# A change to a kernel

A Trainium2 kernel in raw Bass. Each change is traced through the code before it is run; then its result is given, and at the end why.

## The inputs

From the reference program:

~~~python
kernel_name = 'mk_prb_d2_jaxref_r8_3d2618'
~~~

The reference program's inputs, by name, type and shape:

~~~text
L0_attn_x: float32 [16, 512, 128]
L0_attn_wq_w: float32 [128, 128]
L0_attn_wk_w: float32 [128, 128]
L0_attn_wv_w: float32 [128, 128]
L0_attn_q_norm_w: float32 [128]
L0_attn_k_norm_w: float32 [128]
L0_attn_alpha_w: float32 [1, 8192]
L0_attn_theta_w: float32 [1, 8192]
L0_attn_eta_w: float32 [1, 8192]
L0_attn_mem_w0: float32 [256, 128]
L0_attn_mem_w1: float32 [128, 256]
L0_attn_mem_ln_w: float32 [128]
L0_ffn_conv_w: float32 [128, 128, 3]
L0_ffn_conv_b: float32 [128]
L0_ffn_wqkv: float32 [384, 128]
L0_ffn_bqkv: float32 [384]
L0_ffn_wo: float32 [128, 128]
L0_ffn_bo: float32 [128]
L0_ffn_ln1_g: float32 [128]
L0_ffn_ln1_b: float32 [128]
L0_ffn_gate_w: float32 [128, 8]
L0_ffn_gate_b: float32 [8]
L0_ffn_w1: float32 [8, 128, 512]
L0_ffn_b1: float32 [8, 512]
L0_ffn_w2: float32 [8, 512, 128]
L0_ffn_b2: float32 [8, 128]
L0_ffn_ln2_g: float32 [128]
L0_ffn_ln2_b: float32 [128]
L1_attn_Wqkv_w: float32 [384, 128]
L1_attn_Wqkv_b: float32 [384]
L1_attn_conv_w: float32 [128, 128, 3]
L1_attn_conv_b: float32 [128]
L1_attn_out_w: float32 [128, 128]
L1_attn_out_b: float32 [128]
L1_ffn_gate_weight: float32 [32, 128]
L1_ffn_gate_up_proj: float32 [32, 192, 128]
L1_ffn_down_proj: float32 [32, 128, 96]
~~~

## The kernel

This version passes the check below. Parts that the changes do not touch are left out, as marked.

~~~python
from contextlib import ExitStack
from dataclasses import dataclass
import concourse.bass as bass
from concourse import mybir
F32 = mybir.dt.float32
BF16 = mybir.dt.bfloat16
I32 = mybir.dt.int32
ACT = mybir.ActivationFunctionType
ALU = mybir.AluOpType
X = mybir.AxisListType.X
P = 128
D = 128
NB = 16
# ... lines 14 to 16 left out
N = NB * S
# ... lines 18 to 21 left out
H = 16
DH = 8
# ... lines 24 to 30 left out
CAP = 128
ROWS = N + CAP
HALF = P // 2
# ... lines 34 to 49 left out
PLACE = {name: (part, sum(w for _, w in columns[:n]), width)
         for part, columns in COLUMNS.items() for n, (name, width) in enumerate(columns)}
WIDTH = {part: sum(w for _, w in columns) for part, columns in COLUMNS.items()}
class Semaphores(ExitStack):
    def __init__(self):
        super().__init__()
        self.made = []
    def enter_context(self, semaphore):
        self.made.append(super().enter_context(semaphore))
        return self.made[-1]
    def clear(self, sp):
        for sem in self.made:
            sp.sem_clear(sem)
class Signal:
    def __init__(self, ctx, nc, name, per=1, first=0, unit=1):
        self.sem = ctx.enter_context(nc.semaphore(name))
# ... lines 66 to 68 left out
class Own:
    column = None
    def __init__(self, ctx, nc, name, engine, per, first=0):
        self.sem = ctx.enter_context(nc.semaphore(name))
# ... lines 73 to 75 left out
    def done(self, instruction):
        self.k += 1
        instruction.then_inc(self.sem, 1)
        self.engine.wait_ge(self.sem, self.i * self.per + (self.first + self.k))
# ... lines 80 to 85 left out
    for _ in range(3):
# ... lines 87 to 120 left out
class OwnSteps:
    def __init__(self, ctx, nc, name, engine):
        self.sem = ctx.enter_context(nc.semaphore(name))
        self.engine, self.k = engine, 0
    def done(self, instruction):
        self.k += 1
        instruction.then_inc(self.sem, 1)
        self.engine.wait_ge(self.sem, self.k)
    def hold(self, nc):
        nc.vector.memset(Own.column, 0.0)
def learn(nc, ctx0, K, ps, bank, x, xnt_d, mem, memw1t, consts, load_consts, load_layer0):
    with ExitStack() as ctx:
        def sb(name, shape, dt=F32):
            return ctx.enter_context(nc.sbuf_tensor("m_" + name, shape, dt))
# ... lines 135 to 143 left out
        xt = sb("xt", [P, CT * P])
# ... lines 145 to 189 left out
        x_loaded = [sig(f"x_loaded{i}", per=2, unit=16) for i in range(2)]
# ... lines 191 to 273 left out
        with nc.Block() as block:
            @block.sync
            def _(sp):
                def load(n):
                    for b in range(2):
                        sp.dma_start(xin[n % 2][b * CHUNK:(b + 1) * CHUNK, :, :],
                                     x.rearrange("(t b) s d -> b s t d", b=2)[b, n * CHUNK:(n + 1) * CHUNK, :, :]
                                     ).then_inc(x_loaded[n % 2].sem, 16)
                def store(n, h):
                    sp.wait_ge(xt_copied.sem, xt_copied.at(n, h + 1))
                    sp.dma_start(xnt_d.rearrange("(b d) s -> d b s", d=D)[:, h * CT:(h + 1) * CT, n * CHUNK:(n + 1) * CHUNK],
                                 xt[:, h * HW:(h + 1) * HW].rearrange("p (b s) -> p b s", s=CHUNK)).then_inc(xt_stored.sem, 16)
# ... lines 286 to 298 left out
            def _(pe):
# ... lines 300 to 464 left out
            def _(act):
# ... lines 466 to 474 left out
                def copy_xt(n, h):
# ... lines 476 to 479 left out
                    nc.scalar.activation(xt[:, h * HW:(h + 1) * HW], bank[4 + h], ACT.Copy).then_inc(xt_copied.sem, 1)
# ... lines 481 to 517 left out
                def gate_tanh(n):
# ... lines 519 to 522 left out
                    nc.scalar.activation(tg[:, CT:GATES], logits_ps(n)[:, CT:GATES], ACT.Tanh, scale=0.5 / NB).then_inc(tg_ready.sem, 1)
# ... lines 524 to 533 left out
                def less_two(s, h):
                    act.wait_ge(h_ready.sem, h_ready.at(s, h + 1))
                    nc.scalar.activation(dz[:, part(h), :], hid[:, part(h), :], ACT.Copy, bias=-2.0).then_inc(less_ready.sem, 1)
# ... lines 537 to 632 left out
            def _(pool):
# ... lines 634 to 695 left out
            def _(dve):
                own = OwnSteps(ctx0, nc, "m_own", dve)
                def sums(n):
                    dve.wait_ge(x_loaded[n % 2].sem, x_loaded[n % 2].at(n // 2, 2))
# ... lines 700 to 833 left out
class Ring:
    def __init__(self, ctx, nc, name, banks):
        self.ready = ctx.enter_context(nc.semaphore(name + "_ready"))
        self.free = ctx.enter_context(nc.semaphore(name + "_free"))
# ... lines 838 to 841 left out
    def bank(self, *job):
        return self.banks[self.index[job] % len(self.banks)]
    def count(self, *job):
        return self.index[job] + 1
    def room(self, *job):
        return max(0, self.index[job] + 1 - len(self.banks))
class Attention:
    def __init__(self, ctx, csem, nc, K, ps, bank, name, causal, turns, n_keys, side="left"):
        def sb(n, shape, dt=F32):
            return ctx.enter_context(nc.sbuf_tensor(f"{name}_{n}", shape, dt, side=side))
        def sig(n):
            return csem.enter_context(nc.semaphore(f"{name}_{n}"))
        self.nc, self.K, self.bank, self.causal, self.turns = nc, K, bank, causal, turns
        self.name, self.n_keys, self.ahead = name, n_keys, side == "right"
        self.m = Ring(csem, nc, name + "_m", [ps[:, 0:2, :], ps[:, 2:4, :]])
        self.s = Ring(csem, nc, name + "_s", [bank[4], bank[5], bank[6]])
        self.acc = bank[7]
        self.qk = sb("qk", [P, 2, S])
# ... lines 860 to 872 left out
        self.fresh = []
# ... lines 874 to 881 left out
        self.rows_cleared = sig("rows_cleared")
# ... lines 883 to 887 left out
    def late(self, ctx):
        def sb(n, shape, dt=F32):
            return ctx.enter_context(self.nc.sbuf_tensor(f"{self.name}_{n}", shape, dt))
        self.v += [sb(f"v{n}", [P, T, GAP + H * 32]) for n in range(1, self.n_keys)]
        self.maxima = [sb(f"maxima{n}", [P, groups * HG * T]) for n, groups in enumerate((EARLY, G - EARLY))]
        self.shift = [sb(f"shift{n}", [groups * HG * T, 2, P], BF16) for n, groups in enumerate((EARLY, G - EARLY))]
# ... lines 894 to 907 left out
    def cleared(self, p):
        return sum(turn <= p for turn, _, _ in self.fresh)
    def prepared(self, p):
        return sum((kind == "keys") + 1 if self.causal else 2 * (kind == "keys") for turn, kind, _ in self.fresh if turn == p)
    def together(self, s):
        return self.causal and s % T >= T // 2
# ... lines 914 to 926 left out
    def plan(self, more_m, more_s, turns):
        for p in turns:
            for s in range(SLOTS):
                if self.has(p):
                    for j in self.heads(s, 0):
                        self.s.add("exp", p, s, j)
                jobs = [("shift", *job) for job in self.moved(p, s)] + [("context", *job) for job in self.ended(p, s)] + more_m(p, s)
                maxima = [("max", p + 1, s, u) for u in self.units(s)] if self.has(p + 1) else []
                for job in maxima[0:1] + jobs + maxima[1:]:
                    self.m.add(*job)
                if s == WHOLE and self.has(p - 1):
                    self.s.add("whole", p - 1)
                for job in more_s(p, s):
                    self.s.add(*job)
                if self.has(p) and 1 in self.units(s):
                    for j in self.heads(s, 1):
                        self.s.add("exp", p, s, j)
    def pool_setup(self, pool):
        nc = self.nc
        nc.gpsimd.memset(self.one[:, :], 1.0).then_inc(self.tables_ready, 1)
        if self.causal:
            nc.gpsimd.memset(self.cover[:, :, :, :], 0.0).then_inc(self.covers_ready, 1)
            pool.wait_ge(self.covers_ready, 1)
            nc.gpsimd.memset(self.cover[:, 0, :, 0:HALF], 1.0)
            nc.gpsimd.memset(self.cover[:, 1, :, HALF:P], COVER).then_inc(self.covers_ready, 1)
            pool.wait_ge(self.covers_ready, 2)
            own_tile = self.K("tiles", 0, T)[0:P // PITCH, :].unsqueeze(2).broadcast_to([P // PITCH, T, P])
            shift_row = self.K("tiles", T, 1)[0:P // PITCH, :].unsqueeze(2).broadcast_to([P // PITCH, T, P])
            nc.gpsimd.tensor_tensor(self.covers[:, 1], self.cover[:, 1], own_tile, ALU.mult).then_inc(self.covers_ready, 1)
            nc.gpsimd.tensor_tensor(self.covers[:, 0], self.cover[:, 0], own_tile, ALU.mult).then_inc(self.covers_ready, 1)
            pool.wait_ge(self.covers_ready, 3)
            nc.gpsimd.tensor_tensor(self.covers[:, 1], self.covers[:, 1], shift_row, ALU.add).then_inc(self.covers_ready, 1)
# ... lines 959 to 963 left out
    def pool_value(self, pool, n):
        nc, v = self.nc, self.v[n]
# ... lines 966 to 974 stand in the diff
        part = [x[:, 0:n, :] for x in self.part]
# ... lines 976 to 983 stand in the diff
        pool.wait_ge(self.parted, 4 * p + 2)
        nc.gpsimd.tensor_copy(part[1], rest).then_inc(self.parted, 1)
        pool.wait_ge(self.parted, 4 * p + 3)
        nc.gpsimd.tensor_tensor(part[2], rest, part[1], ALU.subtract).then_inc(self.parted, 1)
    def sync_fresh(self, sp, p):
        for n, (turn, kind, x) in enumerate(self.fresh):
            if turn != p:
                continue
            sp.wait_ge(self.rows_cleared, n + 1)
            if self.causal:
                sp.wait_ge(self.covers_ready, 5)
                cover = self.covers[:, int(kind == "keys")].rearrange("r t p -> r (t p)")
                sp.dma_start(x[PARTS::PITCH, :, :], cover.unsqueeze(1).broadcast_to([P // PITCH, H // 2, S])).then_inc(self.fresh_loaded[p], 16)
            if kind == "keys":
                sp.wait_ge(self.tables_ready, 1)
                for w in range(int(self.causal), 2):
                    sp.dma_start(x[SHIFT + w::HALF, :, :], self.one[0:2, :].unsqueeze(1).broadcast_to([2, H // 2, S])
                                 ).then_inc(self.fresh_loaded[p], 16)
# ... lines 1002 to 1005 left out
    def sync_rows(self, sp, p):
        self.sync_fresh(sp, p)
        self.sync_parts(sp, p)
    def sync_parts(self, sp, p):
        sp.wait_ge(self.parted, 4 * p + 4)
        for r in range(PARTS):
            self.query_row(sp, p, r)
            if self.turns[p].first and (p or self.ahead):
                self.key_row(sp, p, r)
    def sync_shift(self, sp, p, n):
        groups = slice(0, 2 * EARLY) if n == 0 else slice(2 * EARLY, 2 * G)
        if p < BUFFERS and self.causal:
# ... lines 1018 to 1022 left out
    def tensor_maxima(self, pe, p, s, u):
        nc, (g, t) = self.nc, divmod(s, T)
        if s == 0 and u == 0:
# ... lines 1026 to 1028 left out
            if p == 0 and self.causal:
                pe.wait_ge(self.tables_ready, 2)
        if self.causal:
            t = T - 1 - t
        w = (t + 1) * P if self.causal else S
        out, qa, ka = self.m.bank("max", p, s, u), self.queries(p), self.keys(p)
        pe.wait_ge(self.m.free, self.m.room("max", p, s, u))
        for k in range(2) if self.together(s) else (0,):
            hh, k0 = 2 * g + u + k, k * w
            for half in range(2):
                rows = slice(half * HALF, half * HALF + SHIFT)
                last = nc.tensor.matmul(out[:, half, k0:k0 + w], qa[rows, hh, t * P:(t + 1) * P], ka[rows, hh, 0:w], start=True, stop=not self.causal)
            if self.causal:
                for n in range(2):
                    for half in range(2):
                        rows = slice(half * HALF, (half + 1) * HALF)
                        k1 = k0 + t * P + n * HALF
                        last = nc.tensor.matmul(out[:, half, k1:k1 + HALF], self.pick[n][rows, :], self.qmask[rows, :], start=False, stop=n == 1)
# ... lines 1047 to 1052 left out
    def tensor_scores(self, pe, p, s, u):
# ... lines 1054 to 1056 left out
        q0 = t * P if self.causal else 0
# ... lines 1058 to 1079 left out
    def tensor_values(self, pe, p, s):
        nc, (g, t) = self.nc, divmod(s, T)
        pe.wait_ge(self.s.free, self.s.count("exp", p, s, self.heads(s, self.units(s)[-1])[-1]))
        if s == 0:
            pe.wait_ge(self.m.free, self.m.count("v", self.turns[p].batch))
        pair, odd = divmod(g, 2)
        if t == 0 and odd == 0:
            pe.wait_ge(self.c_copied, p * PAIRS + pair)
        q0 = t * P if self.causal else 0
        for j in range(HG):
            column = GAP + (pair * 2 * HG + 2 * j + odd) * 32 - GAP * odd
            last = nc.tensor.matmul(self.acc[32 * j:32 * (j + 1), q0:S], self.values(p)[:, t, column:column + 32],
                                    self.prob[:, s % 2, j, q0:S], start=odd == 0 and t == 0, stop=odd == 1 and t == T - 1)
        last.then_inc(self.pv_ready, 1)
# ... lines 1094 to 1130 left out
    def scalar_exponentials(self, act, p, s, u):
        if u == 0 and p * SLOTS + s >= 2:
            act.wait_ge(self.pv_ready, p * SLOTS + s - 1)
        q0 = s % T * P if self.causal else 0
# ... lines 1135 to 1148 left out
    def scalar_rows(self, act):
        act.wait_ge(self.rows_cleared, self.cleared(0))
# ... lines 1151 to 1163 left out
                self.scalar_context(act, *job)
        if p == -2:
            self.scalar_rows(act)
# ... lines 1167 to 1175 stand in the diff
        dve.wait_ge(self.parted, 2)
# ... lines 1177 to 1183 stand in the diff
            t = T - 1 - t
        w = (t + 1) * P if self.causal else S
        if g < EARLY:
# ... lines 1187 to 1217 left out
    def vector_values(self, dve, batch, bias):
        src = self.m.bank("v", batch)[:, 0, :].rearrange("p (t h d) -> p t h d", t=T, d=DH)
        out = self.v[batch % len(self.v)][:, :, GAP:].rearrange("p t (h x) -> p t h x", x=32)[:, :, :, 0:DH]
        bias = bias.rearrange("p (h d) -> p h d", d=DH).unsqueeze(1).broadcast_to([P, T, H, DH])
        if batch < len(self.v):
            dve.wait_ge(self.values_cleared, 2 * (batch + 1))
        dve.wait_ge(self.m.ready, self.m.count("v", batch))
        self.nc.vector.tensor_tensor(out, src, bias, ALU.add).then_inc(self.m.free, 1)
# ... lines 1226 to 1241 left out
class Mix:
    def __init__(self, ctx, ctx0, nc):
        def sb(name, shape, dt=F32):
            return ctx.enter_context(nc.sbuf_tensor("a_" + name, shape, dt))
# ... lines 1246 to 1251 left out
        self.zero_ready = sig("zero_ready")
        self.zero_stored = sig("zero_stored", unit=16)
# ... lines 1254 to 1266 left out
        self.my_copied = sig("my_copied", first=-1)
# ... lines 1268 to 1284 left out
        self.xn2_ready = sig("xn2_ready")
# ... lines 1286 to 1295 left out
def attend0(nc, ctx0, K, ps, bank, a, x, mem, memw1t, consts_loaded, learned, xnt_d, xc_d, ctxt_d):
    with ExitStack() as ctx:
        def sb(name, shape, dt=F32):
            return ctx.enter_context(nc.sbuf_tensor("c_" + name, shape, dt))
        def sig(name):
            return ctx0.enter_context(nc.semaphore("c_" + name))
        xt = [sb(f"xt{n}", [P, S + 2]) for n in range(2)]
# ... lines 1303 to 1305 left out
        att = Attention(ctx, ctx0, nc, K, ps, bank, "c", False, turns, 3)
        att.late(ctx)
        CONVOLVE, QUERIES, KEYS, VALUES = (0, 2), 4, 5, 6
# ... lines 1309 to 1322 left out
        x_loaded = [sig(f"x_loaded{n}") for n in range(2)]
# ... lines 1324 to 1339 left out
        with nc.Block() as block:
            @block.sync
            def _(sp):
                def load_x(b):
                    sp.dma_start(xt[b % 2][:, 1:S + 1], xnt_d[b * P:(b + 1) * P, :]).then_inc(x_loaded[b % 2], 16)
                load_x(0)
                load_x(1)
                for p in range(-2, NB + 1):
# ... lines 1348 to 1361 left out
                    if p == LAST - 1:
# ... lines 1363 to 1365 left out
                        sp.wait_ge(xc_stored, 16 * NB)
# ... lines 1367 to 1370 left out
                sp.wait_ge(xc_stored, 16 * NB)
                sp.wait_ge(ctxt_stored, 16 * NB)
            @block.gpsimd
            def _(pool):
# ... lines 1375 to 1398 left out
            def _(pe):
                def extra(p, s):
# ... lines 1401 to 1403 left out
                    if s in CONVOLVE:
                        n = CONVOLVE.index(s)
                        out = att.s.bank("conv", b, n)[:, 0:S // 2]
                        if n == 0:
                            pe.wait_ge(x_loaded[b % 2], 16 * (b // 2 + 1))
# ... lines 1409 to 1429 left out
                def first_batch(job):
                    out = att.m.bank(job)
                    pe.wait_ge(att.m.free, att.m.room(job))
                    if job == "z":
# ... lines 1434 to 1437 left out
                        for t in range(T):
                            cols = slice(t * P, (t + 1) * P)
                            nc.tensor.matmul(tiled(out, 0)[:, t, :], ctxt0[:, cols], K("out0"), start=True, stop=False)
                            last = nc.tensor.matmul(tiled(out, 0)[:, t, :], xc0[:, cols], K("ident"), start=False, stop=True)
# ... lines 1442 to 1466 left out
                for p in range(-2, NB + 1):
                    att.tensor_turn(pe, p, extra, extra_m)
            @block.scalar
            def _(act):
                cols = K("cols0")
# ... lines 1472 to 1486 left out
                def extra(p, s):
# ... lines 1488 to 1491 left out
                    if s in CONVOLVE:
# ... lines 1493 to 1497 left out
                        nc.scalar.activation(xc[:, n * (S // 2):(n + 1) * (S // 2)], att.s.bank("conv", b, n)[:, 0:S // 2], ACT.Identity, bias=cols[:, 0:1]
                                             ).then_inc(att.s.free, 1)
                    if s == QUERIES:
# ... lines 1501 to 1503 left out
                        nc.scalar.activation(att.qk[:, 0, :], att.s.bank("q", b), ACT.Identity, bias=cols[:, 1:2]).then_inc(att.s.free, 1)
                    if s == KEYS:
                        act.wait_ge(att.s.ready, att.s.count("k", b))
                        nc.scalar.activation(att.qk[:, 1, :], att.s.bank("k", b), ACT.Identity, bias=cols[:, 2:3]).then_inc(att.s.free, 1)
                for p in range(-2, NB + 1):
                    att.scalar_turn(act, p, whole, extra)
            @block.vector
            def _(dve):
# ... lines 1512 to 1518 stand in the diff
                        first_batch(job_of(p, s))
                def first_batch(job):
                    out = att.m.bank(job)
                    q2 = a.q2[0]
                    if job == "z":
                        dve.wait_ge(att.parted, 4 * NB)
# ... lines 1525 to 1571 left out
                att.vector_clear(att.fresh[:att.cleared(0)])
                for p in range(-2, NB + 1):
                    att.vector_turn(dve, p, own, extra)
class Front:
    QUERIES, KEYS, VALUES = 0, 4, 8
    def __init__(self, ctx, csem, nc, K, ps, bank, xnt2_d):
        self.nc, self.K, self.xnt2_d = nc, K, xnt2_d
        self.xt = [ctx.enter_context(nc.sbuf_tensor(f"b_xt{n}", [P, S], F32, side="right")) for n in range(2)]
        self.x_loaded = [csem.enter_context(nc.semaphore(f"b_x_loaded{n}")) for n in range(2)]
        self.firsts, self.seconds = [Turn(b, True) for b in range(NB)], [Turn(b, False) for b in range(NB)]
        self.turns = self.firsts[0:2]
        for b in range(NB - 2):
# ... lines 1584 to 1620 stand in the diff
        def sb(name, shape, dt=F32):
            return ctx.enter_context(nc.sbuf_tensor("a_" + name, shape, dt))
        def tiled(b):
# ... lines 1624 to 1629 left out
        xt = sb("xt", [P, S])
# ... lines 1631 to 1633 left out
        zeros = sb("zeros", [P, D + E1])
# ... lines 1635 to 1658 left out
        zero_ready = a.zero_ready
        zero_stored = a.zero_stored
# ... lines 1661 to 1673 left out
        my_copied = a.my_copied
# ... lines 1675 to 1691 left out
        xn2_ready = a.xn2_ready
# ... lines 1693 to 1702 left out
        def made(engine, signal, m):
            engine.wait_ge(signal.sem, signal.at(m, signal.per))
        def is_last(m):
            return isinstance(m, int) and m == NB - 1
# ... lines 1707 to 1709 left out
        def steps(engine, ahead, experts, behind, looped=lambda i: None, after=lambda: None, early=lambda m: None, done=lambda: None):
            early(1)
            experts(0, 0, lambda e: ahead(1, 1, e))
            with engine.Fori(0, NB // 2 - 1) as i:
                looped(i)
                for n in (1, 0):
                    m = i * 2 + (2 - n)
                    def between(e):
                        behind(m - 1, 1 - n, e)
                        ahead(m + 1, 1 - n, e)
                    early(m + 1)
                    experts(m, n, between)
            after()
            experts(NB - 1, 1, lambda e: behind(NB - 2, 0, e))
            done()
            for e in range(E0):
                behind(NB - 1, 1, e)
# ... lines 1727 to 1732 stand in the diff
                    made_before(sp, z_ready, m)
                    sp.dma_start(xc[:, :], xc_d[bass.ds(m * P, P), :]).then_inc(context_loaded.sem, 16)
                    sp.dma_start(ctxt[:, :], ctxt_d[bass.ds(m * P, P), :]).then_inc(context_loaded.sem, 16)
                def ahead(m, n, e):
# ... lines 1737 to 1740 left out
                def behind(m, n, e):
                    if e == 0:
                        made(sp, sum_ready, m)
# ... lines 1744 to 1751 stand in the diff
                    if e == 2:
                        made(sp, xt2_ready, m)
                        sp.dma_start(xnt2_d[bass.ds(m * P, P), :], xt2[:, :]).then_inc(xt2_stored.sem, 16)
                    if e == 6:
                        made(sp, wts_ready, m)
                        sp.dma_start(table_d[bass.ds(m * S, S), D:D + E1].rearrange("(t p) d -> p t d", p=P), wts[:, :, :]
                                     ).then_inc(wts_stored.sem, 16)
# ... lines 1759 to 1771 stand in the diff
            @block.tensor
            def _(pe):
                def ahead(m, n, e):
                    if e == 1:
                        made(pe, xt_loaded, m)
                        made_before(pe, my_copied, m)
                        for t in range(T):
                            last = nc.tensor.matmul(tiled(1)[:, t, :], xt[:, t * P:(t + 1) * P], K("wq"), start=True, stop=True)
# ... lines 1780 to 1782 left out
                        for t in range(T):
                            cols = slice(t * P, (t + 1) * P)
                            nc.tensor.matmul(tiled(0)[:, t, :], ctxt[:, cols], K("out0"), start=True, stop=False)
                            last = nc.tensor.matmul(tiled(0)[:, t, :], xc[:, cols], K("ident"), start=False, stop=True)
# ... lines 1787 to 1814 left out
                def behind(m, n, e):
                    if e == 2:
                        made(pe, xn2_ready, m)
# ... lines 1818 to 1842 left out
                def experts(m, n, between):
                    up(m, n, 0)
                    for e in range(E0):
                        if e + 1 < E0:
# ... lines 1847 to 1856 stand in the diff
                def ahead(m, n, e):
                    if e == 1:
                        made(act, mq_ready, m)
                        made_before(act, sum_ready, m, 2)
                        nc.scalar.activation(q2[n][:, :, :], tiled(1), ACT.Tanh, scale=0.5).then_inc(mqt_ready.sem, 1)
                    if e == 3:
                        made(act, x1p_ready, m)
                        nc.scalar.activation(x1t[n][:, :], bank[0], ACT.Identity, bias=cols[:, 4:5], scale=cols[:, 3:4]).then_inc(x1t_ready.sem, 1)
# ... lines 1865 to 1872 left out
                    if e == 6:
                        made(act, my_ready, m)
                        nc.scalar.activation(yy[:, :, :], tiled(1), ACT.Copy).then_inc(my_copied.sem, 1)
                        made(act, my_copied, m)
                        nc.scalar.activation(sq[:, :, :], yy[:, :, :], ACT.Square).then_inc(my_squared.sem, 1)
                def behind(m, n, e):
# ... lines 1879 to 1885 left out
                def hidden(m, e):
                    if e >= 2 or not isinstance(m, int) or m:
                        act.wait_ge(down_ready.sem, down_ready.at(m, e - 1))
                    for f in range(FC):
                        u = e * FC + f
                        act.wait_ge(up_ready.sem, up_ready.at(m, u + 1))
                        nc.scalar.activation(hid[:, e % 2, f, :], bank[4 + u % 3], ACT.Relu, bias=K("upb0", u, 1)).then_inc(hid_ready.sem, 1)
                def experts(m, n, between):
                    hidden(m, 0)
                    for e in range(E0):
# ... lines 1896 to 1902 stand in the diff
                own = Own(ctx0, nc, "a_pool_own", pool, 2 * (2 * E0))
                def ahead(m, n, e):
                    if e == 1:
# ... lines 1906 to 1921 left out
                def behind(m, n, e):
                    pass
                def experts(m, n, between):
                    for e in range(E0):
                        between(e)
                def looped(i):
                    own.first, own.k, own.i = own.k, 0, i
# ... lines 1929 to 1936 stand in the diff
                own = Own(ctx0, nc, "a_own", dve, per)
                def ahead(m, n, e):
# ... lines 1939 to 1977 left out
                def behind(m, n, e):
# ... lines 1979 to 1984 left out
                    if e == 1:
                        made(dve, sum_ready, m)
                        made_before(dve, xn2_stored, m)
                        last = normalise(nc, own, xn2, acc[n], stats, mv, var[:, :], rstd[:, :], tmp[:, :], 1e-5)
# ... lines 1989 to 1995 stand in the diff
                        nc.vector.tensor_tensor(rl[:, :, :], lg, along(rmax[:, :], E1), ALU.subtract).then_inc(rl_ready.sem, 1)
                    if e == 6:
                        made(dve, rexp_ready, m)
# ... lines 1999 to 2014 left out
                def experts(m, n, between):
                    made(dve, acc_ready, m)
                    for e in range(E0):
                        dve.wait_ge(down_ready.sem, down_ready.at(m, e + 1))
                        for t in range(T):
                            last = nc.vector.scalar_tensor_tensor(acc[n][:, t, :], tiled(2 + e % 2)[:, t, :], gprob[n][:, t, e:e + 1], acc[n][:, t, :], ALU.mult, ALU.add)
# ... lines 2021 to 2032 stand in the diff
GROUPS = E1 // Q
class Routed:
    LOCAL, SELECT, ROWS, UP, GATE, HIDDEN, DOWN = 2, 4, 1, (5, 6), 7, 9, 11
    TOTAL, BEFORE, INCLUDED = 9, 10, 11
    def __init__(self, ctx, csem, nc, K, att, start, chosen, gate_up, down, table_d, sum_d):
        def sb(name, shape, dt=F32):
            return ctx.enter_context(nc.sbuf_tensor("r_" + name, shape, dt))
        def sig(name):
            return csem.enter_context(nc.semaphore("r_" + name))
        self.nc, self.K, self.att, self.start = nc, K, att, start
        self.gate_up, self.down, self.table_d, self.sum_d = gate_up, down, table_d, sum_d
# ... lines 2044 to 2050 left out
        self.count = sb("count", [NT, Q * P], BF16)
# ... lines 2052 to 2066 left out
        self.still = sb("still", [P, 2])
# ... lines 2068 to 2082 left out
    def jobs_s(self, p, s):
# ... lines 2084 to 2090 left out
        if h is not None:
            if s == self.ROWS:
# ... lines 2093 to 2100 left out
    def jobs_m(self, p, s):
        g = self.finding(p)
        return [("sel", g)] if g is not None and s == self.SELECT else []
    def tensor_s(self, pe, p, s):
        nc, ring = self.nc, self.att.s
        for job in self.jobs_s(p, s):
# ... lines 2107 to 2157 left out
    def scalar(self, act, p, s):
        nc, ring = self.nc, self.att.s
        for job in self.jobs_s(p, s):
            src = ring.bank(*job)
            act.wait_ge(ring.ready, ring.count(*job))
            if job[0] == "total":
                act.wait_ge(self.tables_ready, 1)
                last = nc.scalar.activation(self.total[0:NT, :], src[0:NT, 0:E1], ACT.Copy)
            if job[0] == "excl":
                last = nc.scalar.activation(self.excl[:, :], src[0:NT, 0:E1], ACT.Copy)
            if job[0] == "local":
                if job[1]:
                    act.wait_ge(self.att.m.ready, self.att.m.count("sel", job[1] - 1))
                last = nc.scalar.activation(self.count[:, :], src[0:NT, :], ACT.Copy)
            if job[0] == "rt":
                last = nc.scalar.activation(self.rt[:, :], src, ACT.Copy)
            if job[0] == "gu":
                both = src[:, 0:4 * F1].rearrange("p (q x) -> p q x", q=2)
                pair = slice(2 * job[2], 2 * job[2] + 2)
                nc.scalar.activation(self.th[:, pair, :], both[:, :, 0:F1], ACT.Tanh, scale=0.5)
                last = nc.scalar.activation(self.gu[:, pair, :], both, ACT.Copy)
            if job[0] == "ht":
                last = nc.scalar.activation(self.ht[:, :], src[0:F1, :], ACT.Copy, scale=0.5)
            if job[0] == "eo":
                g = job[1]
                if g >= 2:
                    act.wait_ge(self.added, 16 * Q * (g - 1))
                for q in range(Q):
                    last = nc.scalar.activation(self.out[g % 2][:, q, :], src[:, q * D:(q + 1) * D], ACT.Copy,
                                                scale=self.row[g % 2][:, q, D + g * Q + q:D + g * Q + q + 1])
            last.then_inc(ring.free, 1)
    def vector(self, dve, p, s, own):
        nc, s_ring, m_ring = self.nc, self.att.s, self.att.m
        if p == -1 and s == self.INCLUDED:
            dve.wait_ge(s_ring.free, s_ring.count("excl"))
            own.done(nc.vector.tensor_tensor(self.incl[:, :], self.excl[:, :], self.total[0:NT, :], ALU.add))
        g = self.finding(p)
        if g is not None and s == self.LOCAL:
            group = slice(g * Q, (g + 1) * Q)
            slots = self.K("slots")[0:NT, :].unsqueeze(1).broadcast_to([NT, Q, CAP])
            if g:
                dve.wait_ge(m_ring.ready, m_ring.count("sel", g - 1))
            nc.vector.tensor_tensor(self.passed[:, :, :], slots, self.incl[:, group].unsqueeze(2).broadcast_to([NT, Q, CAP]), ALU.is_ge)
            own.done(nc.vector.tensor_tensor(self.onehot[:, :, :], slots, self.excl[:, group].unsqueeze(2).broadcast_to([NT, Q, CAP]), ALU.is_ge))
            nc.vector.tensor_tensor(self.onehot[:, :, :], self.onehot[:, :, :], self.passed[:, :, :], ALU.subtract).then_inc(self.hot_ready, 1)
        if g is not None and s == self.SELECT:
            src = m_ring.bank("sel", g)
            dve.wait_ge(m_ring.ready, m_ring.count("sel", g))
            nc.vector.tensor_scalar(self.tiles[:, :], src[:, 1, 0:Q], float(P), None, ALU.mult)
            nc.vector.tensor_scalar(self.below[:, :, :], src[:, 0, :].rearrange("p (q k) -> p q k", q=Q), self.K("slot"), None, ALU.is_le
                                    ).then_inc(m_ring.free, 1)
            dve.wait_ge(m_ring.free, m_ring.count("sel", g))
            own.done(nc.vector.tensor_reduce(self.slot[:, :], self.below[:, :, :], X, ALU.add))
            own.done(nc.vector.tensor_tensor(self.slot[:, :], self.tiles[:, :], self.slot[:, :], ALU.add))
            nc.vector.tensor_scalar(self.index[:, g * Q:(g + 1) * Q], self.slot[:, :], self.K("spare"), None, ALU.min).then_inc(self.index_ready, 1)
        g = self.passing(p)
        if g is not None and s == self.GATE:
            dve.wait_ge(s_ring.free, s_ring.count("gu", g, 1))
            if g:
                dve.wait_ge(s_ring.ready, s_ring.count("ht", g - 1))
            own.done(nc.vector.scalar_tensor_tensor(self.th[:, :, :], self.th[:, :, :], 1.0, self.gu[:, :, 0:F1], ALU.add, ALU.mult))
            nc.vector.tensor_tensor(self.h[:, :, :], self.th[:, :, :], self.gu[:, :, F1:2 * F1], ALU.mult).then_inc(self.h_ready, 1)
# ... lines 2220 to 2222 left out
        nc.gpsimd.tensor_copy(self.earlier[:, :], self.K("before"))
# ... lines 2224 to 2271 left out
def layer1(nc, ctx0, K, front, chosen, gate_up, down, table_d, sum_d, result):
    with ExitStack() as ctx:
        def sb(name, shape, dt=F32):
            return ctx.enter_context(nc.sbuf_tensor("b_" + name, shape, dt))
        def sig(name):
            return ctx0.enter_context(nc.semaphore("b_" + name))
        xt, x_loaded, turns, firsts, seconds = front.xt, front.x_loaded, front.turns, front.firsts, front.seconds
        cpad = [sb(f"cpad{n}", [P, S + 2]) for n in range(2)]
        ctxt = sb("ctxt", [P, S])
        before = sb("before", [P, T, D])
# ... lines 2282 to 2284 left out
        att = front.att
        att.late(ctx)
        QUERIES, KEYS, VALUES, CONVOLVE, OUTPUT = Front.QUERIES, Front.KEYS, Front.VALUES, (4, 8), 5
# ... lines 2288 to 2328 left out
        with nc.Block() as block:
            @block.sync
            def _(sp):
# ... lines 2332 to 2362 left out
                sp.wait_ge(res_stored, 16 * NB)
            @block.gpsimd
            def _(pool):
# ... lines 2366 to 2389 left out
            def _(pe):
                def extra(p, s):
                    if s == QUERIES and first(p + 2):
                        b = turns[p + 2].batch
                        pe.wait_ge(x_loaded[b % 2], 16 * (b // 2 + 1))
                        pe.wait_ge(att.s.free, att.s.room("q", p + 2))
                        nc.tensor.matmul(att.s.bank("q", p + 2), K("q1"), xt[b % 2][:, :], start=True, stop=True).then_inc(att.s.ready, 1)
                    if s == KEYS and first(p + 2):
                        b = turns[p + 2].batch
                        pe.wait_ge(att.s.free, att.s.room("k", p + 2))
                        nc.tensor.matmul(att.s.bank("k", p + 2), K("k1"), xt[b % 2][:, :], start=True, stop=True).then_inc(att.s.ready, 1)
# ... lines 2401 to 2429 left out
            def _(act):
                cols = K("cols1")
# ... lines 2432 to 2442 left out
                def extra(p, s):
                    if s == QUERIES and first(p + 2):
                        act.wait_ge(att.s.ready, att.s.count("q", p + 2))
                        act.wait_ge(att.parted, 4 * (p + 2) - 2)
                        nc.scalar.activation(att.qk[:, 0, :], att.s.bank("q", p + 2), ACT.Identity, bias=cols[:, 0:1]).then_inc(att.s.free, 1)
                    if s == KEYS and first(p + 2):
                        act.wait_ge(att.s.ready, att.s.count("k", p + 2))
                        nc.scalar.activation(att.qk[:, 1, :], att.s.bank("k", p + 2), ACT.Identity, bias=cols[:, 1:2]).then_inc(att.s.free, 1)
# ... lines 2451 to 2461 left out
            def _(dve):
# ... lines 2463 to 2480 left out
def fused(nc, x, shared, memory, layer0_in, layer1_in, gate_up, down, result):
    given = {"shared": shared, "memory": memory, "layer0": layer0_in, "layer1": layer1_in}
    with ExitStack() as ctx:
        consts = {}
        loaded = ctx.enter_context(nc.semaphore("consts_loaded"))
        loaded0 = ctx.enter_context(nc.semaphore("consts0_loaded"))
        loaded1 = ctx.enter_context(nc.semaphore("consts1_loaded"))
        def hold(stack, part):
            consts[part] = stack.enter_context(nc.sbuf_tensor("consts_" + part, [P, WIDTH[part]], F32))
        def K(name, offset=0, width=None):
            part, start, w = PLACE[name]
            return consts[part][:, start + offset:start + offset + (w if width is None else width)]
# ... lines 2493 to 2501 left out
        bank = [psum[:, i, :] for i in range(8)]
# ... lines 2503 to 2505 left out
        xnt2_d = nc.dram_tensor("xnt2", [NB * P, S], F32, kind="Internal").ap()
        table_d = nc.dram_tensor("table", [ROWS, D + E1], F32, kind="Internal").ap()
        sum_d = nc.dram_tensor("sum", [ROWS, D], F32, kind="Internal").ap()
        with ExitStack() as first:
# ... lines 2510 to 2523 left out
            front = Front(ctx, ctx, nc, K, ps, bank, xnt2_d)
            mixture(nc, ctx, K, ps, bank, a, front, x, xnt_d, xc_d, ctxt_d, mem, memw1t, chosen, xnt2_d, table_d, sum_d)
        layer1(nc, ctx, K, front, chosen, gate_up, down, table_d, sum_d, result)
def pack(inputs):
# ... lines 2528 to 2530 left out
    def put(name, m, offset=0):
        part, start, _ = PLACE[name]
# ... lines 2533 to 2608 left out
~~~

## The check

Each version is built for the chip and then run in the instruction-level simulator with its race detector on. The run must end, and the outputs must be finite and agree with the reference within bounds. A version can fail by a data race, a semaphore race, a deadlock, NaN or inf, wrong values, a read of memory that it has not written, or a refusal by the build. The simulator fills memory that was never written with NaN and refuses most reads of bytes that still belong to an earlier tile. The race detector takes semaphore waits and drains, with what follows from them, as order. Queue order serves between TensorE's matmuls and transposes, except in the row-tile case below; on another engine it does not order a compute instruction's write after an earlier compute instruction's read, whatever the distance. It also counts as data races, when nothing orders them, two engines on one PSUM bank and 32-partition quadrant, reads included; two matmuls from different row tiles of one tiling mode into one bank and quadrant; and two Pool instructions in which different Q7 cores both read or both write the same 16 partitions, the cores being counted from each operand's start partition. A wait on an engine's compute instruction covers its earlier compute instructions. Most reads of SBUF or PSUM bytes last written under another tensor's name are refused, padding included.

## Change 1, to the kernel above

~~~diff
--- before.py
+++ after.py
@@ -966,9 +966,6 @@
         nc.gpsimd.memset(v[:, :, :], 0.0).then_inc(self.values_cleared, 1)
         pool.wait_ge(self.values_cleared, 2 * n + 1)
         nc.gpsimd.memset(v[:, :, GAP:].rearrange("p t (h x) -> p t h x", x=32)[:, :, :, DH:DH + 1], 1.0).then_inc(self.values_cleared, 1)
-    def pool_clear(self):
-        for _, _, x in self.fresh:
-            self.nc.gpsimd.memset(x[:, :, :], 0.0).then_inc(self.rows_cleared, 1)
     def pool_parts(self, pool, p, ready):
         nc, n = self.nc, 1 + self.turns[p].first
         qk, rest = self.qk[:, 0:n, :], self.rest[:, 0:n, :]
@@ -976,8 +973,6 @@
         pool.wait_ge(self.s.free, ready)
         if p:
             pool.wait_ge(self.rows_loaded, 16 * self.loads(p - 1))
-        elif self.causal:
-            pool.wait_ge(self.covers_ready, 5)
         nc.gpsimd.tensor_copy(part[0], qk).then_inc(self.parted, 1)
         pool.wait_ge(self.parted, 4 * p + 1)
         nc.gpsimd.tensor_tensor(rest, qk, part[0], ALU.subtract).then_inc(self.parted, 1)
@@ -1167,9 +1162,8 @@
     def vector_clear(self, buffers):
         for _, _, x in buffers:
             self.nc.vector.memset(x[:, :, :], 0.0).then_inc(self.rows_cleared, 1)
-    def vector_first(self, dve, ready):
-        nc = self.nc
-        dve.wait_ge(self.s.free, ready)
+    def vector_first(self):
+        nc, dve = self.nc, self.nc.vector
         nc.vector.tensor_copy(self.part[0][:, :, :], self.qk[:, :, :]).then_inc(self.parted, 1)
         dve.wait_ge(self.parted, 1)
         nc.vector.tensor_tensor(self.rest[:, :, :], self.qk[:, :, :], self.part[0][:, :, :], ALU.subtract).then_inc(self.parted, 1)
@@ -1177,7 +1171,6 @@
         nc.vector.tensor_copy(self.part[1][:, :, :], self.rest[:, :, :]).then_inc(self.parted, 1)
         dve.wait_ge(self.parted, 3)
         nc.vector.tensor_tensor(self.part[2][:, :, :], self.rest[:, :, :], self.part[1][:, :, :], ALU.subtract).then_inc(self.parted, 1)
-        self.vector_clear(self.fresh[self.cleared(0):])
     def vector_maxima(self, dve, p, s, u):
         g, t = divmod(s, T)
         if self.causal:
@@ -1512,7 +1505,9 @@
                 own = OwnSteps(ctx0, nc, "c_own", dve)
                 def extra(p, s):
                     if s == VALUES and p == -2:
-                        att.vector_first(dve, att.s.count("k", 0))
+                        dve.wait_ge(att.s.free, att.s.count("k", 0))
+                        att.vector_first()
+                        att.vector_clear(att.fresh[att.cleared(0):])
                     if s == VALUES and att.has(p + 2):
                         att.vector_values(dve, p + 2, K("vbias0"))
                     if job_of(p, s):
@@ -1584,37 +1579,37 @@
             self.turns += [self.firsts[b + 2], self.seconds[b]]
         self.turns += self.seconds[NB - 2:]
         self.att = Attention(ctx, csem, nc, K, ps, bank, "b", True, self.turns, 4, side="right")
-        jobs_m = {self.VALUES: [("v", 0)]}
-        jobs_s = {self.QUERIES: [("q", 0)], self.KEYS: [("k", 0)]}
-        self.att.plan(lambda p, s: jobs_m.get(s, []), lambda p, s: jobs_s.get(s, []), range(-2, -1))
+        self.att.plan(lambda p, s: [("v", 0)] if s == self.VALUES else [], lambda p, s: [], range(-2, -1))
+        self.projected = csem.enter_context(nc.semaphore("b_projected"))
+        self.copied = csem.enter_context(nc.semaphore("b_copied"))
     def load_x(self, sp, b):
         sp.dma_start(self.xt[b % 2][:, :], self.xnt2_d[b * P:(b + 1) * P, :]).then_inc(self.x_loaded[b % 2], 16)
     def pool_setup(self, pool):
         self.att.pool_setup(pool)
-        self.att.pool_clear()
-    def pool_parts(self, pool):
-        self.att.pool_parts(pool, 0, self.att.s.count("k", 0))
-    def sync_setup(self, sp):
+    def sync_loads(self, sp):
         self.load_x(sp, 0)
         self.load_x(sp, 1)
-        self.att.sync_fresh(sp, 0)
-    def sync_rows(self, sp):
-        self.att.sync_parts(sp, 0)
-    def tensor(self, pe):
+    def tensor_projection(self, pe):
+        nc, xt = self.nc, self.xt[0]
+        pe.wait_ge(self.x_loaded[0], 16)
+        for k, name in enumerate(("q1", "k1")):
+            nc.tensor.matmul(self.att.bank[k], self.K(name), xt[:, :], start=True, stop=True).then_inc(self.projected, 1)
+    def tensor_values(self, pe):
         nc, att, xt = self.nc, self.att, self.xt[0]
-        pe.wait_ge(self.x_loaded[0], 16)
-        nc.tensor.matmul(att.s.bank("q", 0), self.K("q1"), xt[:, :], start=True, stop=True).then_inc(att.s.ready, 1)
-        nc.tensor.matmul(att.s.bank("k", 0), self.K("k1"), xt[:, :], start=True, stop=True).then_inc(att.s.ready, 1)
+        pe.wait_ge(self.copied, 2)
         for t in range(T):
             last = nc.tensor.matmul(att.m.bank("v", 0)[:, 0, t * P:(t + 1) * P], xt[:, t * P:(t + 1) * P], self.K("v1"), start=True, stop=True)
         last.then_inc(att.m.ready, 1)
     def scalar(self, act):
         nc, att, cols = self.nc, self.att, self.K("cols1")
-        act.wait_ge(att.s.ready, att.s.count("q", 0))
-        nc.scalar.activation(att.qk[:, 0, :], att.s.bank("q", 0), ACT.Identity, bias=cols[:, 0:1]).then_inc(att.s.free, 1)
-        act.wait_ge(att.s.ready, att.s.count("k", 0))
-        nc.scalar.activation(att.qk[:, 1, :], att.s.bank("k", 0), ACT.Identity, bias=cols[:, 1:2]).then_inc(att.s.free, 1)
-    def vector(self, dve):
+        for k in range(2):
+            act.wait_ge(self.projected, k + 1)
+            nc.scalar.activation(att.qk[:, k, :], att.bank[k], ACT.Identity, bias=cols[:, k:k + 1]).then_inc(self.copied, 1)
+    def vector_parts(self, dve):
+        dve.wait_ge(self.att.covers_ready, 5)
+        dve.wait_ge(self.copied, 2)
+        self.att.vector_first()
+    def vector_values(self, dve):
         self.att.vector_values(dve, 0, self.K("vbias1"))
 def mixture(nc, ctx0, K, ps, bank, a, front, x, xnt_d, xc_d, ctxt_d, mem, memw1t, chosen, xnt2_d, table_d, sum_d):
     with ExitStack() as ctx:
@@ -1727,6 +1722,9 @@
         with nc.Block() as block:
             @block.sync
             def _(sp):
+                sp.wait_ge(zero_ready.sem, 1)
+                sp.dma_start(table_d[N:ROWS, :], zeros[:, :]).then_inc(zero_stored.sem, 16)
+                sp.dma_start(sum_d[N:ROWS, :], zeros[:, 0:D]).then_inc(zero_stored.sem, 16)
                 def early(m):
                     made_before(sp, mq_ready, m)
                     sp.dma_start(xt[:, :], xnt_d[bass.ds(m * P, P), :]).then_inc(xt_loaded.sem, 16)
@@ -1744,8 +1742,6 @@
                         sp.dma_start(sum_d[bass.ds(m * S, S), :].rearrange("(t p) d -> p t d", p=P), acc[n][:, :, :]
                                      ).then_inc(sum_stored.sem, 16)
                     if e == 1:
-                        if is_last(m):
-                            front.sync_rows(sp)
                         made(sp, xn2_ready, m)
                         sp.dma_start(table_d[bass.ds(m * S, S), 0:D].rearrange("(t p) d -> p t d", p=P), xn2[:, :, :]
                                      ).then_inc(xn2_stored.sem, 16)
@@ -1759,13 +1755,14 @@
                 def experts(m, n, between):
                     for e in range(E0):
                         between(e)
+                        if is_last(m) and e == 3:
+                            front.att.sync_fresh(sp, 0)
+                        if is_last(m) and e == 5:
+                            front.att.sync_parts(sp, 0)
                 def after():
                     made(sp, xt2_stored, NB - 3)
-                    front.sync_setup(sp)
+                    front.sync_loads(sp)
                 steps(sp, ahead, experts, behind, early=early, after=after)
-                sp.wait_ge(zero_ready.sem, 1)
-                sp.dma_start(table_d[N:ROWS, :], zeros[:, :]).then_inc(zero_stored.sem, 16)
-                sp.dma_start(sum_d[N:ROWS, :], zeros[:, 0:D]).then_inc(zero_stored.sem, 16)
                 sp.wait_ge(zero_stored.sem, 32)
                 for signal in (sum_stored, xn2_stored, xt2_stored, wts_stored):
                     sp.wait_ge(signal.sem, signal.at(NB, 0))
@@ -1847,10 +1844,10 @@
                             up(m, n, e + 1)
                         down(m, n, e)
                         between(e)
-                def done():
-                    made(pe, my_copied, NB - 1)
-                    front.tensor(pe)
-                steps(pe, ahead, experts, behind, done=done)
+                        if is_last(m) and e == 1:
+                            made(pe, my_copied, m)
+                            front.tensor_projection(pe)
+                steps(pe, ahead, experts, behind, done=lambda: front.tensor_values(pe))
             @block.scalar
             def _(act):
                 cols = K("cols0")
@@ -1896,7 +1893,9 @@
                         if e + 1 < E0:
                             hidden(m, e + 1)
                         between(e)
-                steps(act, ahead, experts, behind, done=lambda: front.scalar(act))
+                        if is_last(m) and e == 1:
+                            front.scalar(act)
+                steps(act, ahead, experts, behind)
             @block.gpsimd
             def _(pool):
                 nc.gpsimd.memset(zeros[:, :], 0.0).then_inc(zero_ready.sem, 1)
@@ -1929,8 +1928,9 @@
                 def after():
                     own.end()
                     own.k, own.i = 0, NB // 2 - 1
+                    made(pool, xn2_ready, NB - 2)
                     front.pool_setup(pool)
-                steps(pool, ahead, experts, behind, looped, after, done=lambda: front.pool_parts(pool))
+                steps(pool, ahead, experts, behind, looped, after)
             @block.vector
             def _(dve):
                 per = 2 * (2 + E0 + AHEAD_STEPS + BEHIND_STEPS) - 4
@@ -1989,7 +1989,7 @@
                         last.then_inc(xn2_ready.sem, 1)
                     if e == 4:
                         if is_last(m):
-                            front.vector(dve)
+                            front.vector_values(dve)
                         made(dve, route_ready, m)
                         lg = bank[7][:, 0:T * E1].rearrange("p (t e) -> p t e", t=T)
                         own.done(nc.vector.reduce_max(rmax[:, :], lg, X))
@@ -2021,12 +2021,17 @@
                         own.done(last)
                         nc.vector.sem_inc(down_used.sem, 1)
                         between(e)
+                        if is_last(m) and e in CLEARED:
+                            front.att.vector_clear(front.att.fresh[CLEARED[e]])
+                            if e == 3:
+                                front.vector_parts(dve)
                 def looped(i):
                     own.first, own.k, own.i = own.k, 0, i
                 def after():
                     own.end()
                     own.k, own.i = 0, NB // 2 - 1
                 steps(dve, ahead, experts, behind, looped, after)
+CLEARED = {2: slice(0, 2), 4: slice(2, 4), 5: slice(4, 6), 6: slice(6, 7)}
 AHEAD_STEPS = NORMALISE_STEPS + 4 + RSQRT_STEPS + 2 + 2 + 4 + RSQRT_STEPS
 BEHIND_STEPS = 2 * NORMALISE_STEPS + 3 + 1 + 7
 Q = 4
~~~

### Trace

1. Hunks in order.
 - `pool_clear` is removed (Pool memsets of `fresh`, `rows_cleared`).
 - `pool_parts` loses the `covers_ready` wait for p = 0.
 - `vector_first` loses its `s.free` wait and its trailing `vector_clear`; it takes `dve` from `nc.vector`.
 - The layer-0 `extra` takes over that wait and that clear.
 - `Front`: ring "s" jobs q and k leave the plan. New semaphores `b_projected` and `b_copied`. Projections go to `att.bank[0]` and `att.bank[1]`. New methods are `tensor_projection`, `tensor_values`, `scalar`, `vector_parts`, `vector_values`, `sync_loads`.
 - SP in `mixture`: the zero stores move to the top; `front.sync_rows` leaves `behind`; `sync_fresh` comes after e == 3 and `sync_parts` after e == 5 of the last batch.
 - PE: projection after e == 1 of the last batch, values in `done`.
 - ACT: copies after e == 1 of the last batch.
 - Pool: a wait on `xn2_ready` before `pool_setup`; `pool_parts` is gone from `done`.
 - DVE: `vector_values` renamed at e == 4; clears and `vector_parts` in `experts`; a `CLEARED` table.

2. Does layer 0 keep its behaviour? Old order inside `vector_first(dve, ready)`: `s.free` wait, four part instructions, then `vector_clear(self.fresh[self.cleared(0):])`. New `extra` writes the same three pieces in that order. `nc.vector.wait_ge` is an ordinary engine call. Layer 0 is unchanged.

3. Zero stores. `sp.wait_ge(zero_ready.sem, 1)` is met by Pool's first instruction, `memset(zeros[:, :], 0.0).then_inc(zero_ready.sem, 1)`. The stores go to rows N..ROWS of `table_d` and `sum_d`, while the batch stores cover m*S..(m+1)*S, below N. The closing `sp.wait_ge(zero_stored.sem, 32)` still stands. Nothing is lost here.

4. Pool's new wait, `made(pool, xn2_ready, NB - 2)`: can it hold itself up? `xn2_ready` for batch 14 is incremented by DVE in `behind(14, 0, 1)`, inside `experts(15, 1, ...)`. Before `after()`, Pool has run `ahead` for batch 15, in the last loop trip (i = 6, n = 0, m = 14, `ahead(15, ...)`). Pool's remaining work is `pass` in `behind`. Thus nothing printed on the DVE path to batch 14's `xn2` asks for a later Pool step. `pool_setup` then follows, and `covers_ready` runs 1, 2, 3, 4, 5 through its printed increments.

5. PE and ACT, last batch, e == 1. PE waits `my_copied` for 15, then `x_loaded[0] >= 16`. SP issues that load in `after()`, behind `xt2_stored` of batch 13, before its own experts(15). Two matmuls bring `projected` to 1 and 2. ACT waits 1 then 2, writes `att.qk[:, 0]` and `att.qk[:, 1]`, and brings `copied` to 2. The operands are an fp32 PSUM read and an SBUF write by ScalarE with a [P, 1] bias, all legal. Does any `behind(14)` step still use banks 0 and 1 after e == 1? PE's `behind` from e == 2 is left out, so the bank of the transposes is not shown; this stays undecided. `tensor_values` waits `copied >= 2` before overwriting bank 0, so the reuse against ACT's read is ordered.

6. DVE's `vector_values` in `behind(15, 1, 4)` waits `m.ready`, raised by `tensor_values` in PE's `done`. `done()` precedes PE's own `behind(15)` loop, and it needs only `copied` 2. That chain is acyclic.

7. Row clearing. `sync_fresh(sp, 0)` waits `rows_cleared >= n + 1` for the entries whose turn is 0. DVE clears `fresh[0:2]` after e == 2, 2:4 after e == 4, 4:6 after e == 5 and 6:7 after e == 6. The build order of `fresh` is left out; if the turn-0 entries are the first two, SP's wait at e == 3 is met after DVE's e == 2. The other waits there are `covers_ready` 5 and `tables_ready` 1, from Pool's setup. This one has a supplier.

8. Now `sync_parts(sp, 0)`. Its first line is `sp.wait_ge(self.parted, 4 * p + 4)`, that is `parted >= 4` for p = 0. Which instructions increment the "b" attention's `parted`? The printed ones are `pool_parts` (four) and `vector_first` (four). Pool's call for p = 0 used to be `done=lambda: front.pool_parts(pool)`; the diff deletes both that argument and `Front.pool_parts`. Hence the four increments must come from `vector_first`, reached through `Front.vector_parts`.

9. Who calls `front.vector_parts(dve)`? One place only:
 `if is_last(m) and e in CLEARED:`
 then inside it `front.att.vector_clear(front.att.fresh[CLEARED[e]])` and `if e == 3:` / `front.vector_parts(dve)`.
 The table is `CLEARED = {2: slice(0, 2), 4: slice(2, 4), 5: slice(4, 6), 6: slice(6, 7)}`. By hand for m = 15:
 - e = 0, 1: not keys, nothing.
 - e = 2: key, clear 0:2; `e == 3` false.
 - e = 3: not a key, so the outer `if` is false and the inner one is never evaluated.
 - e = 4: key, clear 2:4; `e == 3` false.
 - e = 5, 6: keys, clears; `e == 3` false.
 - later e: not keys.
 The inner condition needs e = 3 and the outer one needs e in {2, 4, 5, 6}. Both cannot hold, so `vector_parts` is emitted at no trip.

10. Could the `+` indentation be read otherwise? The inner `if e == 3:` sits at the depth of the `vector_clear` call, one level inside `if is_last(m) and e in CLEARED:`. It is nested. `CLEARED` is a module-level name bound before the kernel is called, so the lookup itself succeeds.

11. Does something else raise `parted` to 4? The next producer is `pool_parts` for p >= 1 in `layer1`. It belongs to a later program part, and for p = 1 it first waits `rows_loaded >= 16 * self.loads(0)`, which the row DMAs of turn 0 are to supply. Those DMAs sit behind SP's `parted >= 4` wait. Even if Pool could run ahead into layer 1, that wait would remain unmet. No other supplier is printed.

12. Consequence. SP reaches experts(15), e == 5, because `is_last(15)` is true and E0 exceeds 6 (`behind` has an e == 6 branch over `range(E0)`). There it waits on `parted >= 4` with the semaphore at 0. SP never gets to `behind(15, 1, 0)`, so the store of `acc` and the later stores of batch 15 are never issued, and the kernel cannot end.

13. Remaining places. `parts` would have been read from `part` by `query_row` without being written, but those DMAs come after the stuck wait and are not issued. Dropping the q and k jobs from ring "s" lowers its indices consistently, since `count` and `room` come from the same index. The bank question of step 5 rests on unprinted lines.

14. Weighing. The unmet wait on `parted` holds on every schedule: its only producer for turn 0 is guarded by two conditions that exclude each other. The bank overlap of step 5 is only possible and cannot be settled from the printed code. The forecast is a hang in the mixture's last batch, with SP waiting for `parted` to reach 4.

Verdict before the run: it deadlocks (chance of passing: 2 in 100).

### Result

The version deadlocked.

~~~text
DeadlockException: Deadlock detected!
simulate(): machine quiescent with 17 timeline(s) still parked — deadlock:
  core 0 I-14178: parked on SemWait { wait: SyncWait { sync_type: semaphore, id: 248, ant_name: Some("b_parted"), wait_mode: sem_ge_imm, wait_value: Some(4), wait_reg: None }, receive_overhead_ns: 0 }
  core 0 I-17661: parked on SemWait { wait: SyncWait { sync_type: semaphore, id: 210, ant_name: Some("a_wts_stored"), wait_mode: sem_ge_imm, wait_value: Some(240), wait_reg: None }, receive_overhead_ns: 7 }
  core 0 I-17691: parked on SemWait { wait: SyncWait { sync_type: semaphore, id: 97, ant_name: Some("barrier_Pool_Activation_PE_DVE_SP_release"), wait_mode: sem_ge_imm, wait_value: Some(1), wait_reg: None }, receive_overhead_ns: 4 }
[cut]
~~~

## Trying a fix

Steps 9 and 12 found this: `b_parted` stays below the 4 that I-14178 waits for. Likely I-17661 lacks batch 14's store (240 = 15 * 16), due at e == 6 behind it. The message is cut. `vector_parts` needs a condition outside `CLEARED`.

~~~diff
--- before.py
+++ after.py
@@ -2024,6 +2024,6 @@
                         if is_last(m) and e in CLEARED:
                             front.att.vector_clear(front.att.fresh[CLEARED[e]])
-                            if e == 3:
-                                front.vector_parts(dve)
+                        if is_last(m) and e == 3:
+                            front.vector_parts(dve)
                 def looped(i):
                     own.first, own.k, own.i = own.k, 0, i
~~~

DVE now issues the four part instructions after e == 3 of batch 15, so `parted` reaches 4 before SP needs it after e == 5. Their waits, `covers_ready` 5 and `copied` 2, come from Pool's setup and from ACT after e == 1, neither of which needs this step. The risk is a fault that the hang hid: banks 0 and 1 beside the unprinted `behind(14)` steps. The first seems the smaller worry, since the value projection already held bank 0. Chance of passing: 85 in 100.

The patched version passed the check.

The run confirms that the parts are now emitted and that no fault the hang hid shows in the check; the patched version was not run on a chip. The patch cures the fault and gives up no part of the change. The cause's reading of I-17661 rests on left-out lines, as its "Likely" says. The forecast's "before SP needs it" is too strong: nothing orders DVE's parts ahead of SP's arrival, and SP may reach its wait earlier and be held until `parted` is 4. The forecast's bank argument covers bank 0 only, and it leans on a projection that stood in `done`, after PE's `behind(14)` steps; the check raised nothing on bank 1 either.

## Why change 1 failed

The deciding rule is from the code: a wait needs an increment that is emitted, and one in a branch that no trip takes is never emitted. Before the change, Pool's `done=lambda: front.pool_parts(pool)` supplied the four increments without any test on `e`. A chip would hang too (not run), since the Trainium skill's page "Debugging Trainium Hangs" names unsatisfiable semaphore waits as a cause.

The trace in hindsight. The forecast was right. Step 9 decided it, with the keys of `CLEARED` set against the inner `e == 3`; step 8 had narrowed the producers to `vector_first`.

Step 11 is false in "it first waits `rows_loaded >= 16 * self.loads(0)`": the printed `pool_parts` waits on `self.s.free` first and on `rows_loaded` next. The conclusion stands.

Step 1 is false in listing `scalar` among the new methods: the diff keeps `def scalar(self, act):` and rewrites its body.

Step 12 names only batch 15's stores, while the `wts` store of batch 14 is lost as well.

Step 5 (the banks in PE's `behind`), step 7 (the order of `fresh`) and step 13 (`query_row`) rested on left-out lines. The patched version has the same bank reuse and clearing order, so the simulator's check accepts both; that settles nothing about the chip.

To carry over. When the only producer of a semaphore is called under nested conditions, intersect those conditions with the loop's values and table keys, and confirm that the call is emitted often enough to reach the awaited count and that nothing it needs comes after the wait it serves.
